# Deeper software skew of the attention pair pipeline across all five engines, with split context operands double-buffered inside the second weight half and the transposed probabilities moved to other PSUM banks

A Trainium2 kernel in raw Bass, reviewed for correctness before it was run.

## The reference

~~~python
import numpy as np
import jax
import jax.numpy as jnp
def _softmax(x, axis=-1):
    return jax.nn.softmax(x, axis=axis)
def _gelu(x):
    return jax.nn.gelu(x, approximate=True)
def _silu(x):
    return jax.nn.silu(x)
def _sigmoid(x):
    return jax.nn.sigmoid(x)
def _layernorm(x, axis=-1, eps=1e-05):
    m = jnp.mean(x, axis=axis, keepdims=True)
    v = jnp.var(x, axis=axis, keepdims=True)
    return (x - m) / jnp.sqrt(v + eps)
def _scatter_add(tgt, idx, src, axis=0):
    return tgt.at[idx].add(src)
def _segment_sum(src, seg, n):
    return jax.ops.segment_sum(src, seg, n)
kernel_name = 'mk_xattn_ffn_d1_seqx_r4_c1189e'
def setup_inputs(seed: int=0):
    np.random.seed(seed)
    _w = jnp.asarray
    def _rec_inputs():
        import jax
        import jax.numpy as jnp
        _rk = jax.random.key(seed)
        x = -0.0003929 + 0.9999 * jax.random.normal(jax.random.fold_in(_rk, 1), (16, 112, 256), jnp.float32)
        _lenS = 112 - jax.random.randint(jax.random.fold_in(_rk, 7), (16,), 0, max(1, 112 // 4) + 1, jnp.int32)
        _lenS2 = 375 - jax.random.randint(jax.random.fold_in(_rk, 8), (16,), 0, max(1, 375 // 4) + 1, jnp.int32)
        _ctx_1024P = jax.random.normal(jax.random.fold_in(_rk, 11), (16, 16, 256), jnp.float32)
        _ctx_1024c = jax.random.dirichlet(jax.random.fold_in(_rk, 511), 0.3 * jnp.ones((16,), jnp.float32), (16, 375))
        _ctx_1024t = jnp.einsum('bsk,bkd->bsd', _ctx_1024c, _ctx_1024P)
        _ctx_1024t = _ctx_1024t * jax.lax.rsqrt(jnp.mean(jnp.square(_ctx_1024t)) + 1e-12) * 0.953939
        ctx_1024 = 2.81802e-05 + 1.00001 * (_ctx_1024t + 0.3 * jax.random.normal(jax.random.fold_in(_rk, 611), (16, 375, 256), jnp.float32))
        return (x, ctx_1024)
    x, ctx_1024 = _rec_inputs()
    def _L0_xattn_setup():
        import jax, jax.numpy as jnp
        import numpy as np
        DIM = 256
        B, TQ, TK = (8, 512, 512)
        key = jax.random.key(seed)
        ks = jax.random.split(key, 8)
        s = 1.0 / np.sqrt(DIM)
        return {'texto': jax.random.normal(ks[0], (B, TQ, DIM), dtype=jnp.float32), 'imagen': jax.random.normal(ks[1], (B, TK, DIM), dtype=jnp.float32), 'Wq': jax.random.normal(ks[2], (DIM, DIM), dtype=jnp.float32) * s, 'bq': jnp.zeros((DIM,), dtype=jnp.float32), 'Wk': jax.random.normal(ks[3], (DIM, DIM), dtype=jnp.float32) * s, 'bk': jnp.zeros((DIM,), dtype=jnp.float32), 'Wv': jax.random.normal(ks[4], (DIM, DIM), dtype=jnp.float32) * s, 'bv': jnp.zeros((DIM,), dtype=jnp.float32)}
    _L0_xattn_all = _L0_xattn_setup()
    _L0_xattn_in = {k: v for k, v in _L0_xattn_all.items() if k in ('Wq', 'bq', 'Wk', 'bk', 'Wv', 'bv')}
    del _L0_xattn_all
    def _L0_ffn_setup():
        import jax, jax.numpy as jnp
        import numpy as np
        B, S, H = (2, 256, 256)
        E, F = (8, 1024)
        GATE_TEMP = 0.1
        key = jax.random.key(seed)
        ks = jax.random.split(key, 6)
        s_h = 1.0 / np.sqrt(H)
        s_f = 1.0 / np.sqrt(F)
        return {'hidden_states': jax.random.normal(ks[0], (B, S, H), dtype=jnp.float32), 'w_router': jax.random.normal(ks[1], (H, E), dtype=jnp.float32) * s_h, 'w_gating': jax.random.normal(ks[2], (H, E), dtype=jnp.float32) * s_h, 'w_gate': jax.random.normal(ks[3], (E, H, F), dtype=jnp.float32) * s_h, 'w_up': jax.random.normal(ks[4], (E, H, F), dtype=jnp.float32) * s_h, 'w_down': jax.random.normal(ks[5], (E, F, H), dtype=jnp.float32) * s_f}
    _L0_ffn_all = _L0_ffn_setup()
    _L0_ffn_in = {k: v for k, v in _L0_ffn_all.items() if k in ('w_router', 'w_gating', 'w_gate', 'w_up', 'w_down')}
    del _L0_ffn_all
    return {'x': x, 'ctx_1024': ctx_1024, 'L0_xattn_Wq': _L0_xattn_in['Wq'], 'L0_xattn_bq': _L0_xattn_in['bq'], 'L0_xattn_Wk': _L0_xattn_in['Wk'], 'L0_xattn_bk': _L0_xattn_in['bk'], 'L0_xattn_Wv': _L0_xattn_in['Wv'], 'L0_xattn_bv': _L0_xattn_in['bv'], 'L0_ffn_w_router': _L0_ffn_in['w_router'], 'L0_ffn_w_gating': _L0_ffn_in['w_gating'], 'L0_ffn_w_gate': _L0_ffn_in['w_gate'], 'L0_ffn_w_up': _L0_ffn_in['w_up'], 'L0_ffn_w_down': _L0_ffn_in['w_down']}
def reference(x, ctx_1024, L0_xattn_Wq, L0_xattn_bq, L0_xattn_Wk, L0_xattn_bk, L0_xattn_Wv, L0_xattn_bv, L0_ffn_w_router, L0_ffn_w_gating, L0_ffn_w_gate, L0_ffn_w_up, L0_ffn_w_down):
    import jax
    import jax.numpy as jnp
    def _L0_xattn_ref(texto, imagen, Wq, bq, Wk, bk, Wv, bv):
        import jax, jax.numpy as jnp
        import numpy as np
        DIM = 256
        B, TQ, TK = (8, 512, 512)
        q = texto @ Wq + bq
        k = imagen @ Wk + bk
        v = imagen @ Wv + bv
        scale = 1.0 / jnp.sqrt(jnp.asarray(texto.shape[-1], dtype=q.dtype))
        scores = jnp.einsum('bqd,bkd->bqk', q, k) * scale
        attn = jax.nn.softmax(scores, axis=-1)
        return jnp.einsum('bqk,bkd->bqd', attn, v)
    def _L0_ffn_ref(hidden_states, w_router, w_gating, w_gate, w_up, w_down):
        import jax, jax.numpy as jnp
        import numpy as np
        B, S, H = (2, 256, 256)
        E, F = (8, 1024)
        GATE_TEMP = 0.1
        x = hidden_states
        router_probs = jax.nn.softmax(jnp.einsum('bsh,he->bse', x, w_router), axis=-1)
        gate_weights = jax.nn.softmax(jnp.einsum('bsh,he->bse', x, w_gating) / GATE_TEMP, axis=-1)
        g = jnp.einsum('bsh,ehf->ebsf', x, w_gate)
        u = jnp.einsum('bsh,ehf->ebsf', x, w_up)
        h = jax.nn.silu(g) * u
        expert_out = jnp.einsum('ebsf,efh->ebsh', h, w_down)
        cw = router_probs * gate_weights
        cw = cw / (jnp.sum(cw, axis=-1, keepdims=True) + 1e-09)
        out = jnp.einsum('ebsh,bse->bsh', expert_out, cw)
        return out
    x = x + _L0_xattn_ref(_layernorm(x, axis=-1), ctx_1024, L0_xattn_Wq, L0_xattn_bq, L0_xattn_Wk, L0_xattn_bk, L0_xattn_Wv, L0_xattn_bv)
    x = x + _L0_ffn_ref(_layernorm(x, axis=-1), L0_ffn_w_router, L0_ffn_w_gating, L0_ffn_w_gate, L0_ffn_w_up, L0_ffn_w_down)
    return x
_drawn_inputs = setup_inputs
def setup_inputs(seed=0):
    import zlib
    import numpy as np
    out = dict(_drawn_inputs(seed))
    spreads = {'L0_xattn_bq': (0.0, 0.312), 'L0_xattn_bk': (0.0, 0.8), 'L0_xattn_bv': (0.0, 0.1)}
    factors = {}
    for name, (base, spread) in spreads.items():
        noise = np.random.default_rng([zlib.crc32(name.encode()), seed]).standard_normal(out[name].shape)
        drawn = base * np.exp(spread * noise) if base else spread * noise
        out[name] = jnp.asarray(drawn.astype(out[name].dtype))
    for name, factor in factors.items():
        out[name] = (out[name] * factor).astype(out[name].dtype)
    return out
~~~

## The kernel before

This version passed the check below.

Parts that the change does not touch are left out, as marked.

~~~python
import concourse.bass as bass
from concourse import mybir
from contextlib import ExitStack
def xattn_ffn_kernel(nc, x, ctx, wq, bq, wk, bk, wv, bv, w_router, w_gating, w_gate, w_up, w_down, out):
    fp32, fp32r = mybir.dt.float32, mybir.dt.float32r
    ALU, ACT, AX = mybir.AluOpType, mybir.ActivationFunctionType, mybir.AxisListType
    B, TQ, D = x.shape
    TK = ctx.shape[1]
    E, _, F = w_gate.shape
    P = 128
    DK = D // P
    KT = 3
    KP = TK // KT
    SK = TK + TK % 2
    PAIRS = B // 2
    TP = 2 * TQ
    T = B * TQ
    CH = 4
    TC = T // CH
    BC = B // CH
    HALVES = 2
    FH = F // HALVES
    FT = FH // P
    STEPS = HALVES * CH * FT
    LAG = 2
    HS = 4
    SCALE = float(D) ** -0.5
    EPS = 1e-5
    TEMP = 0.1
    DMA = 16
# ... lines 31 to 36 left out
    cw_dram = nc.dram_tensor("cw_dram", (E, T), fp32).ap()
    es = ExitStack()
    with es:
        def sb(name, shape, dt=fp32):
            return es.enter_context(nc.sbuf_tensor(name, shape, dt))
        def sem(name):
            return es.enter_context(nc.semaphore(name))
        def at_least(engine, semaphore, count):
            if not isinstance(count, int) or count > 0:
                engine.wait_ge(semaphore, count)
# ... lines 47 to 61 left out
        wr_raw = sb("wr_raw", [P, DK, 2 * E])
        wr_hi = sb("wr_hi", [P, DK, 2 * E], fp32r)
        wr_lo = sb("wr_lo", [P, DK, 2 * E], fp32r)
        xs = sb("xs", [TQ, B, D])
        h_in_hi = sb("h_in_hi", [P, DK, T], fp32r)
        h_in_lo = sb("h_in_lo", [P, DK, T], fp32r)
        w_raw = sb("w_raw", [P, 3, DK * FH])
        w_hi = sb("w_hi", [P, HALVES, 3, DK * FH], fp32r)
        w_lo = sb("w_lo", [P, HALVES, 3, DK * FH], fp32r)
        cn_hi = sb("cn_hi", [KP, 2, KT, D], fp32r)
        cn_lo = sb("cn_lo", [KP, 2, KT, D], fp32r)
        ct_hi = sb("ct_hi", [P, 2, DK, SK], fp32r)
        ct_lo = sb("ct_lo", [P, 2, DK, SK], fp32r)
        xt_hi = sb("xt_hi", [P, DK, TP], fp32r)
        xt_lo = sb("xt_lo", [P, DK, TP], fp32r)
        q_hi = sb("q_hi", [P, DK, TP], fp32r)
        q_lo = sb("q_lo", [P, DK, TP], fp32r)
        pt_hi = sb("pt_hi", [KP, 2, KT, TQ], fp32r)
        pt_lo = sb("pt_lo", [KP, 2, KT, TQ], fp32r)
        st_hi = sb("st_hi", [P, DK, TP], fp32r)
        st_lo = sb("st_lo", [P, DK, TP], fp32r)
        bn1 = sb("bn1", [TQ, 2, 6])
        mv1 = sb("mv1", [TQ, 2, 2])
        var1 = sb("var1", [TQ, 2])
        rstd1 = sb("rstd1", [TQ, 2])
        bn2 = sb("bn2", [TQ, 2, 6])
        mv2 = sb("mv2", [TQ, 2, 2])
# ... lines 89 to 125 left out
        wqk_raw = [w_raw[:, 0, i * DK * D:(i + 1) * DK * D].rearrange("p (k n) -> p k n", k=DK) for i in range(2)]
        wv_raw = w_raw[:, 1, 0:DK * D].rearrange("p (k n) -> p k n", k=DK)
        act = sb("act", [P, 2, TC])
        hid = sb("hid", [P, 2, TC])
        ps = es.enter_context(nc.psum_tensor("ps", [P, 8, 512], fp32))
        ps_x = ps[:, 0, 0:DK * TP].rearrange("p (k t) -> p k t", k=DK)
        ps_qb = ps[0:TQ, 0, DK * TP:DK * TP + 4].rearrange("p (b n) -> p b n", b=2)
        ps_c = ps[:, 1:3, 0:TK]
        ps_s = [ps[0:TQ, 3 + b, 0:SK] for b in range(2)]
        ps_p = [ps[0:KP, 3 + b, 0:KT * TQ].rearrange("p (t q) -> p t q", t=KT) for b in range(2)]
        ps_a = ps[0:TQ, 5, :].rearrange("p (b n) -> p b n", b=2)
        ps_at = ps[:, 5, 0:DK * TP].rearrange("p (k t) -> p k t", k=DK)
        ps_o = ps[0:TQ, 6, :].rearrange("p (b n) -> p b n", b=2)
        ps_x2 = ps[:, 7, 0:DK * TP].rearrange("p (k t) -> p k t", k=DK)
        ps_l = ps[0:TQ, 7, DK * TP:DK * TP + 4 * E].rearrange("p (b n) -> p b n", b=2)
        ps_wt = [ps[:, 1 + i, :].rearrange("p (k n) -> p k n", k=DK) for i in range(2)]
        ps_m = ps[:, 3, :].rearrange("p (k n) -> p k n", k=DK)
        ps_b = ps[:, 4, 0:8]
        ps_g = [ps[:, i, 0:TC] for i in range(2)]
        ps_u = [ps[:, 2 + i, 0:TC] for i in range(2)]
        ps_d = [ps[:, 4 + 2 * i:6 + 2 * i, 0:TC] for i in range(2)]
        ps_cw = ps[:, 6, 0:TQ]
        x_first, x_rest = sem("x_first"), sem("x_rest")
        weights_in, biases_in, router_in = sem("weights_in"), sem("biases_in"), sem("router_in")
        zeros_set, consts_set = sem("zeros_set"), sem("consts_set")
        wt_ready, wt_hi_done, wt_lo_done = sem("wt_ready"), sem("wt_hi_done"), sem("wt_lo_done")
# ... lines 152 to 161 left out
        stats1_done, xn_done = sem("stats1_done"), sem("xn_done")
        stats2_done, xn2_done = sem("stats2_done"), sem("xn2_done")
        top_done, top_all_done, neg_top_done, mass_inverted = sem("top_done"), sem("top_all_done"), sem("neg_top_done"), sem("mass_inverted")
        x1_done, logits_done = sem("x1_done"), sem("logits_done")
        var1_done, rstd1_done, var2_done, rstd2_done = sem("var1_done"), sem("rstd1_done"), sem("var2_done"), sem("rstd2_done")
        bv_added, cn_hi_done, cn_lo_done = sem("bv_added"), sem("cn_hi_done"), sem("cn_lo_done")
        ctx_in, h_in_done = sem("ctx_in"), sem("h_in_done")
        cw_step, lg_exp, cw_ready, cw_rows_ready, cw_rows_done, cw_stored = (
            sem(n) for n in ("cw_step", "lg_exp", "cw_ready", "cw_rows_ready", "cw_rows_done", "cw_stored"))
        cw_in = [sem(f"cw_in{c}") for c in range(CH)]
        w_in, w_hi_done, w_done = sem("w_in"), sem("w_hi_done"), sem("w_done")
        gate_ready, up_ready, down_ready = sem("gate_ready"), sem("up_ready"), sem("down_ready")
        act_done, hid_done, hid_hi_done, hid_lo_done = sem("act_done"), sem("hid_done"), sem("hid_hi_done"), sem("hid_lo_done")
        part_done, acc_done = sem("part_done"), sem("acc_done")
        y_ready, y_done, stored = sem("y_ready"), sem("y_done"), sem("stored")
        def three(w_high, w_low, m_high, m_low):
            return [(w_high, m_high), (w_high, m_low), (w_low, m_high)]
        def accumulate(dst, passes, first=True, last=True):
            for i, (w, m) in enumerate(passes):
                ins = nc.tensor.matmul(dst, w, m, start=first and i == 0, stop=last and i == len(passes) - 1)
            return ins
        def low(dst, src, high):
            return nc.vector.tensor_tensor(dst, src, high.bitcast(fp32), ALU.subtract)
        def half_weights(parts, half):
            gate = parts[:, half, 0, :].rearrange("p (k f) -> p k f", k=DK)
            up = parts[:, half, 1, :].rearrange("p (k f) -> p k f", k=DK)
            down = parts[:, half, 2, :].rearrange("p (t d) -> p t d", t=FT)
            return gate, up, down
        pieces = [(i, slice(j * 512, (j + 1) * 512)) for i in range(3) for j in range(DK * FH // 512)]
        block = es.enter_context(nc.Block())
        @block.sync
        def _(sp):
            sp.dma_start(xs[:, 0:2, :], x_v[:, 0:2, :]).then_inc(x_first, DMA)
            sp.dma_start(ctx_raw, ctx_v[0]).then_inc(ctx_in, DMA)
            for src, dst in ((wq, wqk_raw[0]), (wk, wqk_raw[1]), (wv, wv_raw)):
                sp.dma_start(dst, src.rearrange("(k p) n -> p k n", p=P)).then_inc(weights_in, DMA)
            with nc.allow_non_contiguous_dma("a few short rows"):
                for src, dst in ((bq, bq_sb), (bk, bk_sb)):
                    sp.dma_start(dst[:], src.rearrange("(k p) -> p k", p=P)).then_inc(biases_in, DMA)
                sp.dma_start(bv_all, bv[None, :].broadcast_to((TQ, D))).then_inc(biases_in, DMA)
                sp.dma_start(wr_raw[:, :, 0:E], w_router.rearrange("(k p) n -> p k n", p=P)).then_inc(router_in, DMA)
                sp.dma_start(wr_raw[:, :, E:2 * E], w_gating.rearrange("(k p) n -> p k n", p=P)).then_inc(router_in, DMA)
            sp.dma_start(xs[:, 2:B, :], x_v[:, 2:B, :]).then_inc(x_rest, DMA)
            def load_ctx(p):
                sp.wait_ge(ct_ready, 2 * p)
                sp.wait_ge(cn_lo_done, 2 * p)
                sp.dma_start(ctx_raw, ctx_v[p]).then_inc(ctx_in, DMA)
            def keep_input(p):
                sp.wait_ge(st_hi_done, p + 1)
                sp.wait_ge(st_lo_done, p + 1)
                sp.dma_start(h_in_hi[:, :, bass.ds(p * TP, TP)].bitcast(fp32), st_hi[:, :, :].bitcast(fp32)).then_inc(h_in_done, DMA)
                sp.dma_start(h_in_lo[:, :, bass.ds(p * TP, TP)].bitcast(fp32), st_lo[:, :, :].bitcast(fp32)).then_inc(h_in_done, DMA)
            def load_weights(e, half):
                at_least(sp, w_done, 2 * e + half)
                for i, v in enumerate((gate_v, up_v)):
                    sp.dma_start(w_raw[:, i, :].rearrange("p (k f) -> p k f", k=DK), v[e, half]).then_inc(w_in, DMA)
                sp.dma_start(w_raw[:, 2, :].rearrange("p (t d) -> p t d", t=FT), down_v[e, half]).then_inc(w_in, DMA)
            def load_cw(e, c):
                sp.dma_start(cw_all[:, c * TC:(c + 1) * TC],
                             cw_dram[e, c * TC:(c + 1) * TC][None, :].broadcast_to((P, TC))).then_inc(cw_in[c], DMA)
            load_ctx(1)
            sp.wait_ge(wt_ready, 2)
            sp.wait_ge(wv_lo_done, 1)
            load_weights(0, 0)
            load_ctx(2)
            with sp.Fori(1, PAIRS - 2) as p:
                keep_input(p - 1)
                load_ctx(p + 2)
            load_weights(0, 1)
            for p in range(PAIRS - 3, PAIRS):
                keep_input(p)
            sp.wait_ge(cw_rows_done, 1)
            sp.dma_start(cw_dram.rearrange("e (b t) -> (e b) t", t=TQ), cw_rows[:, :]).then_inc(cw_stored, DMA)
            sp.wait_ge(cw_stored, DMA)
            for c in range(CH):
                load_cw(0, c)
            with sp.Fori(0, E - 1) as e:
                load_weights(e + 1, 0)
                load_weights(e + 1, 1)
# ... lines 241 to 248 left out
        def _(pool):
            nc.gpsimd.memset(ident[:], 0.0).then_inc(zeros_set, 1)
            nc.gpsimd.memset(eps_c[:], EPS)
            nc.gpsimd.memset(power_c[:], -0.5)
            nc.gpsimd.memset(ones[:], 1.0)
            if SK > TK:
                for t in (ct_hi, ct_lo):
                    nc.gpsimd.memset(t[:, :, :, TK:SK].bitcast(fp32), 0.0)
            pool.wait_ge(zeros_set, 1)
            nc.gpsimd.affine_select(out=ident[:], in_=ident[:], compare_op=ALU.not_equal, fill=1.0, base=0,
                                    pattern=[[-1, P]], channel_multiplier=1).then_inc(consts_set, 1)
            pool.wait_ge(consts_set, 1)
            def reciprocal_root(mv, var, root, p, ready, var_sem, done):
                pool.wait_ge(ready, p + 1)
                nc.gpsimd.tensor_tensor(var[:], mv[:, :, 1], eps_c[:], ALU.add).then_inc(var_sem, 1)
                pool.wait_ge(var_sem, p + 1)
                nc.gpsimd.tensor_tensor(root[:], var[:], power_c[:], ALU.pow).then_inc(done, 1)
            def low_ctx(p):
                for b in range(2):
                    pool.wait_ge(cn_hi_done, 2 * p + b + 1)
                    nc.gpsimd.tensor_tensor(cn_lo[:, b, :, :], ctx_raw[:, b, :].rearrange("p (t d) -> p t d", t=KT),
                                            cn_hi[:, b, :, :].bitcast(fp32), ALU.subtract).then_inc(cn_lo_done, 1)
            def add_bv(p):
                pool.wait_ge(xn_done, p + 1)
                for b in range(2):
                    rows = xs[:, bass.ds(2 * p + b, 1), :]
                    ins = nc.gpsimd.tensor_tensor(rows, rows, bv_all[:, None, :], ALU.add)
                ins.then_inc(bv_added, 1)
            def low_weights(e, half):
                n = 2 * e + half
                pool.wait_ge(w_hi_done, n + 1)
                for i, s in pieces:
                    ins = nc.gpsimd.tensor_tensor(w_lo[:, half, i, s], w_raw[:, i, s], w_hi[:, half, i, s].bitcast(fp32), ALU.subtract)
                ins.then_inc(w_done, 1)
            reciprocal_root(mv1, var1, rstd1, 0, stats1_done, var1_done, rstd1_done)
            low_ctx(0)
            pool.wait_ge(biases_in, 3 * DMA)
            add_bv(0)
            def pair(p):
                reciprocal_root(mv1, var1, rstd1, p + 1, stats1_done, var1_done, rstd1_done)
                add_bv(p + 1)
                low_ctx(p + 1)
                reciprocal_root(mv2, var2, rstd2, p, stats2_done, var2_done, rstd2_done)
            pair(0)
            low_weights(0, 0)
            with pool.Fori(1, PAIRS - 1) as p:
                pair(p)
            low_weights(0, 1)
            reciprocal_root(mv2, var2, rstd2, PAIRS - 1, stats2_done, var2_done, rstd2_done)
            def add_part(k, c):
                pool.wait_ge(part_done, k + 1)
                at_least(pool, acc_done, k - 2 * CH + 1)
                a = acc[:, :, c * TC:(c + 1) * TC]
                nc.gpsimd.tensor_tensor(a, a, part[:, c % 2, :, :], ALU.add).then_inc(acc_done, 1)
            def expert(e, first=False, last=False):
                if not first:
                    add_part(2 * CH * e - 1, CH - 1)
                    low_weights(e, 1)
                    for c in range(CH):
                        add_part(2 * CH * e + c, c)
                if not last:
                    low_weights(e + 1, 0)
                for c in range(CH if last else CH - 1):
# ... lines 312 to 317 left out
        def _(sc):
            for i, hi in enumerate((wqt_hi, wkt_hi)):
                sc.wait_ge(wt_ready, i + 1)
                nc.scalar.copy(hi, ps_wt[i]).then_inc(wt_hi_done, 1)
            sc.wait_ge(weights_in, 3 * DMA)
            nc.scalar.copy(wv_hi[:], wv_raw).then_inc(wv_hi_done, 1)
            sc.wait_ge(router_in, 2 * DMA)
            nc.scalar.copy(wr_hi[:], wr_raw[:]).then_inc(wv_hi_done, 1)
            sc.wait_ge(m_ready, 1)
            nc.scalar.mul(m_hi[:], ps_m, SCALE).then_inc(m_hi_done, 1)
            def xt_high(p):
                sc.wait_ge(xt_ready, p + 1)
                nc.scalar.copy(xt_hi[:], ps_x).then_inc(xt_hi_done, 1)
            def ct_high(p, b):
                sc.wait_ge(ct_ready, 2 * p + b + 1)
                nc.scalar.copy(ct_hi[:, b, :, 0:TK], ps_c).then_inc(ct_hi_done, 1)
            def q_high(p):
                sc.wait_ge(q_ready, p + 1)
                for j in range(DK):
                    ins = nc.scalar.activation(q_hi[:, j, :], ps_x[:, j, :], ACT.Identity, bias=qbias[:, j:j + 1])
                ins.then_inc(q_hi_done, 1)
            def exponentials(p):
                sc.wait_ge(neg_top_done, p + 1)
                for b in range(2):
                    nc.scalar.activation(probs[:, b, :], ps_s[b][:, 0:TK], ACT.Exp, bias=neg_top[:, b:b + 1],
                                         accum_out=mass[:, b:b + 1]).then_inc(probs_done, 1)
            def pt_high(p, b):
                sc.wait_ge(pt_ready, 2 * p + b + 1)
                nc.scalar.copy(pt_hi[:, b, :, :], ps_p[b]).then_inc(pt_hi_done, 1)
            def normalise(p):
                sc.wait_ge(mix_ready, p + 1)
                sc.wait_ge(mass_inverted, p + 1)
                for b in range(2):
                    ins = nc.scalar.activation(mix[:, b, :], ps_a[:, b, :], ACT.Identity, scale=inv_mass[:, b:b + 1])
                ins.then_inc(mix_done, 1)
            def at_high(p):
                sc.wait_ge(at_ready, p + 1)
                nc.scalar.copy(at_hi, ps_at).then_inc(at_hi_done, 1)
            def st_high(p):
                sc.wait_ge(x2t_ready, p + 1)
                at_least(sc, h_in_done, 2 * DMA * p)
                nc.scalar.copy(st_hi[:], ps_x2).then_inc(st_hi_done, 1)
            def cn_high(p):
                sc.wait_ge(ctx_in, DMA * (p + 1))
                at_least(sc, mix_ready, p)
                for b in range(2):
                    nc.scalar.copy(cn_hi[:, b, :, :], ctx_raw[:, b, :].rearrange("p (t d) -> p t d", t=KT)).then_inc(cn_hi_done, 1)
            def high_weights(e, half):
                n = 2 * e + half
                sc.wait_ge(w_in, 3 * DMA * (n + 1))
                at_least(sc, down_ready, CH * (n - 1))
                for i, s in pieces:
                    ins = nc.scalar.copy(w_hi[:, half, i, s], w_raw[:, i, s])
                ins.then_inc(w_hi_done, 1)
            cn_high(0)
            xt_high(0)
            ct_high(0, 0)
            ct_high(0, 1)
            sc.wait_ge(vb_done, 1)
            q_high(0)
            def pair(p, first=False, last=False):
                exponentials(p)
                if not last:
                    xt_high(p + 1)
                    ct_high(p + 1, 0)
                pt_high(p, 0)
                pt_high(p, 1)
                if not last:
                    ct_high(p + 1, 1)
                normalise(p)
                if not last:
                    cn_high(p + 1)
                    q_high(p + 1)
                at_high(p)
                if not first:
                    st_high(p - 1)
            pair(0, first=True)
            high_weights(0, 0)
            with sc.Fori(1, PAIRS - 1) as p:
                pair(p)
            high_weights(0, 1)
            pair(PAIRS - 1, last=True)
            st_high(PAIRS - 1)
            sc.wait_ge(cw_step, 2)
            lgv = lg[:, :, :].rearrange("p (b two) e -> p b two e", two=2)
            nc.scalar.activation(lgv[:, :, 0, :], lgv[:, :, 0, :], ACT.Exp)
            nc.scalar.activation(lgv[:, :, 1, :], lgv[:, :, 1, :], ACT.Exp, scale=1.0 / TEMP).then_inc(lg_exp, 1)
            def expert(e, first=False, last=False):
                for s in range(STEPS):
                    n = STEPS * e + s
                    if s == LAG and not first:
                        high_weights(e, 1)
                    if s == STEPS // 2 + LAG and not last:
                        high_weights(e + 1, 0)
                    sc.wait_ge(gate_ready, n + 1)
                    at_least(sc, hid_done, n - 1)
                    nc.scalar.activation(act[:, s % 2, :], ps_g[s % 2], ACT.Silu).then_inc(act_done, 1)
                    sc.wait_ge(hid_done, n + 1)
                    nc.scalar.copy(hs[:, 0, s % HS, :], hid[:, s % 2, :]).then_inc(hid_hi_done, 1)
            expert(0, first=True)
            with sc.Fori(1, E - 1) as e:
# ... lines 419 to 421 left out
        def _(ve):
            def stats1(p):
                for b in range(2):
                    ins = nc.vector.bn_stats(bn1[:, b, :], xs[:, bass.ds(2 * p + b, 1), :])
                nc.vector.drain()
                for b in range(2):
                    ins = nc.vector.bn_aggr(mv1[:, b, :], bn1[:, b, :])
                ins.then_inc(stats1_done, 1)
            def norm1(p):
                ve.wait_ge(rstd1_done, p + 1)
                for b in range(2):
                    ins = nc.vector.tensor_scalar(xn[:, b, :], xs[:, bass.ds(2 * p + b, 1), :], mv1[:, b, 0:1], rstd1[:, b:b + 1],
# ... lines 434 to 441 left out
            def q_low(p):
                ve.wait_ge(q_hi_done, p + 1)
                nc.vector.tensor_reduce(q_bk[:], ps_qb, AX.X, ALU.add)
                for j in range(DK):
                    ins = nc.vector.scalar_tensor_tensor(q_lo[:, j, :], ps_x[:, j, :], qbias[:, j:j + 1],
                                                         q_hi[:, j, :].bitcast(fp32), ALU.add, ALU.subtract)
                ins.then_inc(q_lo_done, 1)
            def maxima(p):
                for b in range(2):
                    ve.wait_ge(scores_ready, 2 * p + b + 1)
                    ins = nc.vector.tensor_reduce(top[:, b:b + 1], ps_s[b][:, 0:TK], AX.X, ALU.max)
                ins.then_inc(top_done, 1)
                ve.wait_ge(top_done, p + 1)
                nc.vector.scalar_tensor_tensor(top_all[:], q_bk[:], c0[:, 0:1], top[:], ALU.add, ALU.add).then_inc(top_all_done, 1)
                ve.wait_ge(top_all_done, p + 1)
                nc.vector.scalar_tensor_tensor(neg_top[:], q_bk[:], c0[:, 0:1], top_all[:], ALU.add, ALU.subtract).then_inc(neg_top_done, 1)
            def pt_low(p, b):
                ve.wait_ge(pt_hi_done, 2 * p + b + 1)
                low(pt_lo[:, b, :, :], ps_p[b], pt_hi[:, b, :, :]).then_inc(pt_lo_done, 1)
            def invert_mass(p):
                ve.wait_ge(probs_done, 2 * p + 2)
                nc.vector.reciprocal(inv_mass[:], mass[:]).then_inc(mass_inverted, 1)
            def at_low(p):
                ve.wait_ge(at_hi_done, p + 1)
                low(at_lo, ps_at, at_hi).then_inc(at_lo_done, 1)
            def st_low(p):
                ve.wait_ge(st_hi_done, p + 1)
                low(st_lo[:], ps_x2, st_hi[:]).then_inc(st_lo_done, 1)
            def residual1(p):
                ve.wait_ge(o_ready, p + 1)
                ve.wait_ge(bv_added, p + 1)
                rows = xs[:, bass.ds(2 * p, 2), :]
                nc.vector.tensor_tensor(rows, rows, ps_o, ALU.add).then_inc(x1_done, 1)
                nc.vector.drain()
                for b in range(2):
                    ins = nc.vector.bn_stats(bn2[:, b, :], xs[:, bass.ds(2 * p + b, 1), :])
                nc.vector.drain()
                for b in range(2):
                    ins = nc.vector.bn_aggr(mv2[:, b, :], bn2[:, b, :])
                ins.then_inc(stats2_done, 1)
            def norm2(p):
                ve.wait_ge(rstd2_done, p + 1)
                for b in range(2):
                    ins = nc.vector.tensor_scalar(xn2[:, b, :], xs[:, bass.ds(2 * p + b, 1), :], mv2[:, b, 0:1], rstd2[:, b:b + 1],
                                                  ALU.subtract, ALU.mult)
                ins.then_inc(xn2_done, 1)
            def keep_logits(p):
                ve.wait_ge(logits_ready, p + 1)
                nc.vector.tensor_copy(logits[:, bass.ds(2 * p, 2), :], ps_l).then_inc(logits_done, 1)
            ve.wait_ge(x_first, DMA)
            stats1(0)
            ve.wait_ge(biases_in, 3 * DMA)
            nc.vector.tensor_tensor(bqk_prod[:], bq_sb[:], bk_sb[:], ALU.mult).then_inc(prod_done, 1)
            norm1(0)
# ... lines 496 to 501 left out
            ve.wait_ge(m_hi_done, 1)
            nc.vector.scalar_tensor_tensor(m_lo[:], ps_m, SCALE, m_hi[:].bitcast(fp32), ALU.mult, ALU.subtract).then_inc(m_lo_done, 1)
            ve.wait_ge(vb_ready, 1)
            nc.vector.tensor_scalar(qbias[:], ps_b[:, 0:DK], SCALE, None, ALU.mult)
            nc.vector.tensor_scalar(c0[:], ps_b[0:TQ, 2 * DK:2 * DK + 1], SCALE, None, ALU.mult)
            nc.vector.tensor_scalar(v_raw[:], ps_b[:, DK:2 * DK], SCALE, None, ALU.mult).then_inc(vb_raw, 1)
            ve.wait_ge(vb_raw, 1)
            nc.vector.tensor_copy(v_split[:, :, 0], v_raw[:]).then_inc(vb_hi, 1)
            ve.wait_ge(vb_hi, 1)
            low(v_split[:, :, 1], v_raw[:], v_split[:, :, 0]).then_inc(vb_done, 1)
            xt_low(0)
            ct_low(0, 0)
            ct_low(0, 1)
            q_low(0)
            ve.wait_ge(x_rest, DMA)
            def pair(p, first=False, last=False):
                if not last:
                    stats1(p + 1)
                if not first:
                    norm2(p - 1)
                ve.wait_ge(q_lo_done, p + 1)
                maxima(p)
                if not last:
                    norm1(p + 1)
                    xt_low(p + 1)
                    ct_low(p + 1, 0)
                pt_low(p, 0)
                pt_low(p, 1)
                if not last:
                    ct_low(p + 1, 1)
                invert_mass(p)
                if not last:
                    q_low(p + 1)
                at_low(p)
                if not first:
                    st_low(p - 1)
                residual1(p)
                if not first:
                    keep_logits(p - 1)
            pair(0, first=True)
            with ve.Fori(1, PAIRS - 1) as p:
                pair(p)
            pair(PAIRS - 1, last=True)
            norm2(PAIRS - 1)
            st_low(PAIRS - 1)
            keep_logits(PAIRS - 1)
            lv = logits[:, :, :].rearrange("p b (two e) -> p (b two) e", two=2)
            ve.wait_ge(logits_done, PAIRS)
            nc.vector.tensor_reduce(lg_top[:], lv, AX.X, ALU.max).then_inc(cw_step, 1)
            ve.wait_ge(cw_step, 1)
            nc.vector.tensor_tensor(lg[:], lv, lg_top[:, :, None].broadcast_to((TQ, 2 * B, E)), ALU.subtract).then_inc(cw_step, 1)
            ve.wait_ge(lg_exp, 1)
            nc.vector.tensor_reduce(lg_sum[:], lg[:], AX.X, ALU.add).then_inc(cw_step, 1)
            ve.wait_ge(cw_step, 3)
            nc.vector.reciprocal(lg_top[:], lg_sum[:]).then_inc(cw_step, 1)
# ... lines 557 to 568 left out
            nc.vector.tensor_tensor(cw_t[:, :, :].rearrange("p e b -> p b e"), cw[:],
                                    lg_sum[:, 0:B, None].broadcast_to((TQ, B, E)), ALU.mult).then_inc(cw_ready, 1)
            def expert(e, first=False, last=False):
                for s in range(STEPS + (LAG if last else 0)):
                    n = STEPS * e + s
# ... lines 574 to 598 left out
            for b in range(B):
                ve.wait_ge(y_ready, b + 1)
                nc.vector.tensor_tensor(xs[:, b, :], xs[:, b, :], ps[0:TQ, b % 4, 0:D], ALU.add).then_inc(y_done, 1)
        @block.tensor
        def _(pe):
# ... lines 604 to 617 left out
            def queries(p):
                pe.wait_ge(xt_lo_done, p + 1)
                for j in range(DK):
                    cols = slice(j * P, (j + 1) * P)
                    accumulate(ps_x[:, j, :], [t for k in range(DK) for t in
                                               three(m_hi[:, k, cols], m_lo[:, k, cols], xt_hi[:, k, :], xt_lo[:, k, :])])
                for b in range(2):
                    rows = slice(b * TQ, (b + 1) * TQ)
                    ins = accumulate(ps_qb[:, b, :], [(xt[:, k, rows], v_split[:, k, :]) for k in range(DK) for xt in (xt_hi, xt_lo)])
                ins.then_inc(q_ready, 1)
            def scores(p, b):
                if b == 0:
                    pe.wait_ge(q_lo_done, p + 1)
                pe.wait_ge(ct_lo_done, 2 * p + b + 1)
                rows = slice(b * TQ, (b + 1) * TQ)
                accumulate(ps_s[b], [t for k in range(DK) for t in
                                     three(q_hi[:, k, rows], q_lo[:, k, rows], ct_hi[:, b, k, :], ct_lo[:, b, k, :])]).then_inc(scores_ready, 1)
            def transpose_probs(p, b):
                pe.wait_ge(probs_done, 2 * p + b + 1)
                for t in range(KT):
                    ins = nc.tensor.transpose(ps_p[b][:, t, :], probs[:, b, t * KP:(t + 1) * KP], ident[0:TQ, 0:TQ])
                ins.then_inc(pt_ready, 1)
            def mix_ctx(p):
                for b in range(2):
                    pe.wait_ge(pt_lo_done, 2 * p + b + 1)
                    pe.wait_ge(cn_lo_done, 2 * p + b + 1)
                    ins = accumulate(ps_a[:, b, :], [x for t in range(KT) for x in
                                                     three(pt_hi[:, b, t, :], pt_lo[:, b, t, :], cn_hi[:, b, t, :], cn_lo[:, b, t, :])])
                ins.then_inc(mix_ready, 1)
            def transpose_mix(p):
                pe.wait_ge(mix_done, p + 1)
                for b in range(2):
                    for k in range(DK):
                        ins = nc.tensor.transpose(ps_at[:, k, b * TQ:(b + 1) * TQ], mix[:, b, k * P:(k + 1) * P], ident[0:TQ, 0:TQ])
                ins.then_inc(at_ready, 1)
            def values(p):
                pe.wait_ge(at_lo_done, p + 1)
                at_least(pe, x1_done, p)
                for b in range(2):
                    rows = slice(b * TQ, (b + 1) * TQ)
                    ins = accumulate(ps_o[:, b, :], [t for k in range(DK) for t in
                                                     three(at_hi[:, k, rows], at_lo[:, k, rows], wv_hi[:, k, :], wv_lo[:, k, :])])
                ins.then_inc(o_ready, 1)
            def transpose_norm2(p):
                pe.wait_ge(xn2_done, p + 1)
                at_least(pe, logits_done, p)
                for b in range(2):
                    for k in range(DK):
                        ins = nc.tensor.transpose(ps_x2[:, k, b * TQ:(b + 1) * TQ], xn2[:, b, k * P:(k + 1) * P], ident[0:TQ, 0:TQ])
                ins.then_inc(x2t_ready, 1)
            def route(p):
                pe.wait_ge(st_lo_done, p + 1)
                for b in range(2):
# ... lines 671 to 683 left out
            for it in range(DK):
                cols = slice(it * P, (it + 1) * P)
                ins = accumulate(ps_m[:, it, :], [t for et in range(DK) for t in
                                                  three(wqt_hi[:, et, cols], wqt_lo[:, et, cols], wkt_hi[:, et, :], wkt_lo[:, et, :])])
            ins.then_inc(m_ready, 1)
            transpose_ctx(0, 0)
            pe.wait_ge(prod_done, 1)
            for i, (hi, lo, bias) in enumerate(((wkt_hi, wkt_lo, bq_sb), (wqt_hi, wqt_lo, bk_sb))):
                for j in range(DK):
                    cols = slice(j * P, (j + 1) * P)
                    accumulate(ps_b[:, i * DK + j:i * DK + j + 1],
                               [(w[:, et, cols].bitcast(fp32), bias[:, et:et + 1]) for et in range(DK) for w in (hi, lo)])
            accumulate(ps_b[0:TQ, 2 * DK:2 * DK + 1], [(ones[:], bqk_prod[:, et:et + 1]) for et in range(DK)]).then_inc(vb_ready, 1)
            transpose_ctx(0, 1)
            pe.wait_ge(m_lo_done, 1)
            pe.wait_ge(vb_done, 1)
            queries(0)
            def pair(p, first=False, last=False):
                scores(p, 0)
                scores(p, 1)
                if not last:
                    transpose_norm(p + 1)
                    transpose_ctx(p + 1, 0)
                transpose_probs(p, 0)
                transpose_probs(p, 1)
                if not last:
                    transpose_ctx(p + 1, 1)
                mix_ctx(p)
                if not last:
                    queries(p + 1)
                transpose_mix(p)
                if not first:
                    transpose_norm2(p - 1)
                values(p)
                if not first:
                    route(p - 1)
            pe.wait_ge(wv_lo_done, 2)
            pair(0, first=True)
            with pe.Fori(1, PAIRS - 1) as p:
                pair(p)
            pair(PAIRS - 1, last=True)
            transpose_norm2(PAIRS - 1)
            route(PAIRS - 1)
            pe.wait_ge(logits_done, PAIRS)
            def expert(e, first=False, last=False):
                for s in range(STEPS + (LAG if last else 0)):
                    n = STEPS * e + s
                    if s < STEPS:
                        half, c, f = s // (CH * FT), s // FT % CH, s % FT
                        gate_hi, up_hi, _ = half_weights(w_hi, half)
                        gate_lo, up_lo, _ = half_weights(w_lo, half)
                        cols, toks = slice(f * P, (f + 1) * P), slice(c * TC, (c + 1) * TC)
                        if s % (CH * FT) == 0:
                            pe.wait_ge(w_done, 2 * e + half + 1)
                        if first and half == 0 and f == 0:
                            pe.wait_ge(h_in_done, 2 * DMA * PAIRS // CH * (c + 1))
                        at_least(pe, act_done, n - 1)
                        accumulate(ps_g[s % 2], [t for k in range(DK) for t in
# ... lines 742 to 779 left out
_INS = ['x', 'ctx_1024', 'L0_xattn_Wq', 'L0_xattn_bq', 'L0_xattn_Wk', 'L0_xattn_bk', 'L0_xattn_Wv', 'L0_xattn_bv',
        'L0_ffn_w_router', 'L0_ffn_w_gating', 'L0_ffn_w_gate', 'L0_ffn_w_up', 'L0_ffn_w_down']
def kernel(**inputs):
# ... lines 783 to 788 left out
    for name in _INS:
        a = _np.ascontiguousarray(inputs[name])
        arrays[f"in_{name}"] = a
        args.append(nc.dram_tensor(f"in_{name}", a.shape, _mybir.dt.from_np(a.dtype), kind="ExternalInput").ap())
    shape = tuple(inputs['x'].shape)
    args.append(nc.dram_tensor("out_dram", shape, _mybir.dt.from_np(_np.dtype('float32')), kind="ExternalOutput").ap())
# ... lines 795 to 797 left out
~~~

## The change

The change delays the second half of each attention pair (probability transposes, context mix, value projection, second norm, router) by one or two trips. The tensor engine can then work on scores and queries of later pairs while the softmax of an earlier one finishes. To allow this, `cn_hi` and `cn_lo` get two slots indexed by `p % 2`, laid over the second half of `w_hi` and `w_lo`, which the expert phase needs only later. `ps_p` moves from the score banks 3 and 4 to banks 5 and 6, and an `inside(p)` guard replaces the first/last flags, so one `pair(p)` body serves prologue, loop and epilogue.

~~~diff
--- before.py
+++ after.py
@@ -67,10 +67,10 @@
         h_in_lo = sb("h_in_lo", [P, DK, T], fp32r)
         w_raw = sb("w_raw", [P, 3, DK * FH])
         w_hi = sb("w_hi", [P, HALVES, 3, DK * FH], fp32r)
         w_lo = sb("w_lo", [P, HALVES, 3, DK * FH], fp32r)
-        cn_hi = sb("cn_hi", [KP, 2, KT, D], fp32r)
-        cn_lo = sb("cn_lo", [KP, 2, KT, D], fp32r)
+        cn_hi, cn_lo = [w[0:KP, HALVES - 1, :, :].rearrange("p a n -> p (a n)")[:, 0:4 * KT * D]
+                        .rearrange("p (s b t d) -> p s b t d", s=2, b=2, t=KT) for w in (w_hi, w_lo)]
         ct_hi = sb("ct_hi", [P, 2, DK, SK], fp32r)
         ct_lo = sb("ct_lo", [P, 2, DK, SK], fp32r)
         xt_hi = sb("xt_hi", [P, DK, TP], fp32r)
         xt_lo = sb("xt_lo", [P, DK, TP], fp32r)
@@ -131,9 +131,9 @@
         ps_x = ps[:, 0, 0:DK * TP].rearrange("p (k t) -> p k t", k=DK)
         ps_qb = ps[0:TQ, 0, DK * TP:DK * TP + 4].rearrange("p (b n) -> p b n", b=2)
         ps_c = ps[:, 1:3, 0:TK]
         ps_s = [ps[0:TQ, 3 + b, 0:SK] for b in range(2)]
-        ps_p = [ps[0:KP, 3 + b, 0:KT * TQ].rearrange("p (t q) -> p t q", t=KT) for b in range(2)]
+        ps_p = [ps[0:KP, 5 + b, 0:KT * TQ].rearrange("p (t q) -> p t q", t=KT) for b in range(2)]
         ps_a = ps[0:TQ, 5, :].rearrange("p (b n) -> p b n", b=2)
         ps_at = ps[:, 5, 0:DK * TP].rearrange("p (k t) -> p k t", k=DK)
         ps_o = ps[0:TQ, 6, :].rearrange("p (b n) -> p b n", b=2)
         ps_x2 = ps[:, 7, 0:DK * TP].rearrange("p (k t) -> p k t", k=DK)
@@ -173,8 +173,10 @@
         gate_ready, up_ready, down_ready = sem("gate_ready"), sem("up_ready"), sem("down_ready")
         act_done, hid_done, hid_hi_done, hid_lo_done = sem("act_done"), sem("hid_done"), sem("hid_hi_done"), sem("hid_lo_done")
         part_done, acc_done = sem("part_done"), sem("acc_done")
         y_ready, y_done, stored = sem("y_ready"), sem("y_done"), sem("stored")
+        def inside(p):
+            return not isinstance(p, int) or 0 <= p < PAIRS
         def three(w_high, w_low, m_high, m_low):
             return [(w_high, m_high), (w_high, m_low), (w_low, m_high)]
         def accumulate(dst, passes, first=True, last=True):
             for i, (w, m) in enumerate(passes):
@@ -223,13 +225,14 @@
             sp.wait_ge(wt_ready, 2)
             sp.wait_ge(wv_lo_done, 1)
             load_weights(0, 0)
             load_ctx(2)
-            with sp.Fori(1, PAIRS - 2) as p:
-                keep_input(p - 1)
+            load_ctx(3)
+            with sp.Fori(2, PAIRS - 2) as p:
+                keep_input(p - 2)
                 load_ctx(p + 2)
             load_weights(0, 1)
-            for p in range(PAIRS - 3, PAIRS):
+            for p in range(PAIRS - 4, PAIRS):
                 keep_input(p)
             sp.wait_ge(cw_rows_done, 1)
             sp.dma_start(cw_dram.rearrange("e (b t) -> (e b) t", t=TQ), cw_rows[:, :]).then_inc(cw_stored, DMA)
             sp.wait_ge(cw_stored, DMA)
@@ -265,10 +268,10 @@
                 nc.gpsimd.tensor_tensor(root[:], var[:], power_c[:], ALU.pow).then_inc(done, 1)
             def low_ctx(p):
                 for b in range(2):
                     pool.wait_ge(cn_hi_done, 2 * p + b + 1)
-                    nc.gpsimd.tensor_tensor(cn_lo[:, b, :, :], ctx_raw[:, b, :].rearrange("p (t d) -> p t d", t=KT),
-                                            cn_hi[:, b, :, :].bitcast(fp32), ALU.subtract).then_inc(cn_lo_done, 1)
+                    nc.gpsimd.tensor_tensor(cn_lo[:, bass.ds(p % 2, 1), b, :, :], ctx_raw[:, b, :].rearrange("p (s t d) -> p s t d", s=1, t=KT),
+                                            cn_hi[:, bass.ds(p % 2, 1), b, :, :].bitcast(fp32), ALU.subtract).then_inc(cn_lo_done, 1)
             def add_bv(p):
                 pool.wait_ge(xn_done, p + 1)
                 for b in range(2):
                     rows = xs[:, bass.ds(2 * p + b, 1), :]
@@ -279,23 +282,31 @@
                 pool.wait_ge(w_hi_done, n + 1)
                 for i, s in pieces:
                     ins = nc.gpsimd.tensor_tensor(w_lo[:, half, i, s], w_raw[:, i, s], w_hi[:, half, i, s].bitcast(fp32), ALU.subtract)
                 ins.then_inc(w_done, 1)
-            reciprocal_root(mv1, var1, rstd1, 0, stats1_done, var1_done, rstd1_done)
-            low_ctx(0)
-            pool.wait_ge(biases_in, 3 * DMA)
-            add_bv(0)
             def pair(p):
-                reciprocal_root(mv1, var1, rstd1, p + 1, stats1_done, var1_done, rstd1_done)
-                add_bv(p + 1)
-                low_ctx(p + 1)
-                reciprocal_root(mv2, var2, rstd2, p, stats2_done, var2_done, rstd2_done)
+                if inside(p + 1):
+                    low_ctx(p + 1)
+                if inside(p - 1):
+                    reciprocal_root(mv2, var2, rstd2, p - 1, stats2_done, var2_done, rstd2_done)
+                if inside(p + 2):
+                    reciprocal_root(mv1, var1, rstd1, p + 2, stats1_done, var1_done, rstd1_done)
+                    add_bv(p + 2)
+            for p in range(2):
+                reciprocal_root(mv1, var1, rstd1, p, stats1_done, var1_done, rstd1_done)
+                if p == 0:
+                    pool.wait_ge(biases_in, 3 * DMA)
+                add_bv(p)
+                if p == 0:
+                    low_ctx(0)
             pair(0)
+            pair(1)
             low_weights(0, 0)
-            with pool.Fori(1, PAIRS - 1) as p:
+            with pool.Fori(2, PAIRS - 2) as p:
+                pair(p)
+            for p in range(PAIRS - 2, PAIRS + 1):
                 pair(p)
             low_weights(0, 1)
-            reciprocal_root(mv2, var2, rstd2, PAIRS - 1, stats2_done, var2_done, rstd2_done)
             def add_part(k, c):
                 pool.wait_ge(part_done, k + 1)
                 at_least(pool, acc_done, k - 2 * CH + 1)
                 a = acc[:, :, c * TC:(c + 1) * TC]
@@ -358,11 +369,12 @@
                 at_least(sc, h_in_done, 2 * DMA * p)
                 nc.scalar.copy(st_hi[:], ps_x2).then_inc(st_hi_done, 1)
             def cn_high(p):
                 sc.wait_ge(ctx_in, DMA * (p + 1))
-                at_least(sc, mix_ready, p)
-                for b in range(2):
-                    nc.scalar.copy(cn_hi[:, b, :, :], ctx_raw[:, b, :].rearrange("p (t d) -> p t d", t=KT)).then_inc(cn_hi_done, 1)
+                at_least(sc, mix_ready, p - 1)
+                for b in range(2):
+                    nc.scalar.copy(cn_hi[:, bass.ds(p % 2, 1), b, :, :],
+                                   ctx_raw[:, b, :].rearrange("p (s t d) -> p s t d", s=1, t=KT)).then_inc(cn_hi_done, 1)
             def high_weights(e, half):
                 n = 2 * e + half
                 sc.wait_ge(w_in, 3 * DMA * (n + 1))
                 at_least(sc, down_ready, CH * (n - 1))
@@ -374,31 +386,36 @@
             ct_high(0, 0)
             ct_high(0, 1)
             sc.wait_ge(vb_done, 1)
             q_high(0)
-            def pair(p, first=False, last=False):
-                exponentials(p)
-                if not last:
+            def pair(p):
+                if inside(p - 1):
+                    pt_high(p - 1, 0)
+                    pt_high(p - 1, 1)
+                if inside(p):
+                    exponentials(p)
+                if inside(p + 1):
                     xt_high(p + 1)
                     ct_high(p + 1, 0)
-                pt_high(p, 0)
-                pt_high(p, 1)
-                if not last:
+                if inside(p - 1):
+                    normalise(p - 1)
+                if inside(p - 2):
+                    st_high(p - 2)
+                if inside(p + 1):
                     ct_high(p + 1, 1)
-                normalise(p)
-                if not last:
+                if inside(p - 1):
+                    at_high(p - 1)
+                if inside(p + 1):
                     cn_high(p + 1)
                     q_high(p + 1)
-                at_high(p)
-                if not first:
-                    st_high(p - 1)
-            pair(0, first=True)
+            pair(0)
+            pair(1)
             high_weights(0, 0)
-            with sc.Fori(1, PAIRS - 1) as p:
+            with sc.Fori(2, PAIRS - 2) as p:
+                pair(p)
+            for p in range(PAIRS - 2, PAIRS + 2):
                 pair(p)
             high_weights(0, 1)
-            pair(PAIRS - 1, last=True)
-            st_high(PAIRS - 1)
             sc.wait_ge(cw_step, 2)
             lgv = lg[:, :, :].rearrange("p (b two) e -> p b two e", two=2)
             nc.scalar.activation(lgv[:, :, 0, :], lgv[:, :, 0, :], ACT.Exp)
             nc.scalar.activation(lgv[:, :, 1, :], lgv[:, :, 1, :], ACT.Exp, scale=1.0 / TEMP).then_inc(lg_exp, 1)
@@ -450,8 +467,9 @@
                 for b in range(2):
                     ve.wait_ge(scores_ready, 2 * p + b + 1)
                     ins = nc.vector.tensor_reduce(top[:, b:b + 1], ps_s[b][:, 0:TK], AX.X, ALU.max)
                 ins.then_inc(top_done, 1)
+                ve.wait_ge(q_lo_done, p + 1)
                 ve.wait_ge(top_done, p + 1)
                 nc.vector.scalar_tensor_tensor(top_all[:], q_bk[:], c0[:, 0:1], top[:], ALU.add, ALU.add).then_inc(top_all_done, 1)
                 ve.wait_ge(top_all_done, p + 1)
                 nc.vector.scalar_tensor_tensor(neg_top[:], q_bk[:], c0[:, 0:1], top_all[:], ALU.add, ALU.subtract).then_inc(neg_top_done, 1)
@@ -513,39 +531,44 @@
             ct_low(0, 0)
             ct_low(0, 1)
             q_low(0)
             ve.wait_ge(x_rest, DMA)
-            def pair(p, first=False, last=False):
-                if not last:
-                    stats1(p + 1)
-                if not first:
-                    norm2(p - 1)
-                ve.wait_ge(q_lo_done, p + 1)
-                maxima(p)
-                if not last:
-                    norm1(p + 1)
+            stats1(1)
+            norm1(1)
+            def pair(p):
+                if inside(p - 1):
+                    invert_mass(p - 1)
+                    pt_low(p - 1, 0)
+                    pt_low(p - 1, 1)
+                if inside(p):
+                    maxima(p)
+                if inside(p + 1):
                     xt_low(p + 1)
                     ct_low(p + 1, 0)
-                pt_low(p, 0)
-                pt_low(p, 1)
-                if not last:
+                if inside(p - 2):
+                    st_low(p - 2)
+                if inside(p + 1):
                     ct_low(p + 1, 1)
-                invert_mass(p)
-                if not last:
+                if inside(p - 1):
+                    at_low(p - 1)
+                if inside(p + 1):
                     q_low(p + 1)
-                at_low(p)
-                if not first:
-                    st_low(p - 1)
-                residual1(p)
-                if not first:
-                    keep_logits(p - 1)
-            pair(0, first=True)
-            with ve.Fori(1, PAIRS - 1) as p:
+                if inside(p - 1):
+                    residual1(p - 1)
+                if inside(p + 2):
+                    stats1(p + 2)
+                if inside(p - 1):
+                    norm2(p - 1)
+                if inside(p + 2):
+                    norm1(p + 2)
+                if inside(p - 2):
+                    keep_logits(p - 2)
+            pair(0)
+            pair(1)
+            with ve.Fori(2, PAIRS - 2) as p:
                 pair(p)
-            pair(PAIRS - 1, last=True)
-            norm2(PAIRS - 1)
-            st_low(PAIRS - 1)
-            keep_logits(PAIRS - 1)
+            for p in range(PAIRS - 2, PAIRS + 2):
+                pair(p)
             lv = logits[:, :, :].rearrange("p b (two e) -> p (b two) e", two=2)
             ve.wait_ge(logits_done, PAIRS)
             nc.vector.tensor_reduce(lg_top[:], lv, AX.X, ALU.max).then_inc(cw_step, 1)
             ve.wait_ge(cw_step, 1)
@@ -633,17 +656,19 @@
                 accumulate(ps_s[b], [t for k in range(DK) for t in
                                      three(q_hi[:, k, rows], q_lo[:, k, rows], ct_hi[:, b, k, :], ct_lo[:, b, k, :])]).then_inc(scores_ready, 1)
             def transpose_probs(p, b):
                 pe.wait_ge(probs_done, 2 * p + b + 1)
+                if b == 1:
+                    at_least(pe, x1_done, p)
                 for t in range(KT):
                     ins = nc.tensor.transpose(ps_p[b][:, t, :], probs[:, b, t * KP:(t + 1) * KP], ident[0:TQ, 0:TQ])
                 ins.then_inc(pt_ready, 1)
             def mix_ctx(p):
                 for b in range(2):
                     pe.wait_ge(pt_lo_done, 2 * p + b + 1)
                     pe.wait_ge(cn_lo_done, 2 * p + b + 1)
                     ins = accumulate(ps_a[:, b, :], [x for t in range(KT) for x in
-                                                     three(pt_hi[:, b, t, :], pt_lo[:, b, t, :], cn_hi[:, b, t, :], cn_lo[:, b, t, :])])
+                                                     three(pt_hi[:, b, t, :], pt_lo[:, b, t, :], cn_hi[:, p % 2, b, t, :], cn_lo[:, p % 2, b, t, :])])
                 ins.then_inc(mix_ready, 1)
             def transpose_mix(p):
                 pe.wait_ge(mix_done, p + 1)
                 for b in range(2):
@@ -651,9 +676,8 @@
                         ins = nc.tensor.transpose(ps_at[:, k, b * TQ:(b + 1) * TQ], mix[:, b, k * P:(k + 1) * P], ident[0:TQ, 0:TQ])
                 ins.then_inc(at_ready, 1)
             def values(p):
                 pe.wait_ge(at_lo_done, p + 1)
-                at_least(pe, x1_done, p)
                 for b in range(2):
                     rows = slice(b * TQ, (b + 1) * TQ)
                     ins = accumulate(ps_o[:, b, :], [t for k in range(DK) for t in
                                                      three(at_hi[:, k, rows], at_lo[:, k, rows], wv_hi[:, k, :], wv_lo[:, k, :])])
@@ -697,34 +721,39 @@
             transpose_ctx(0, 1)
             pe.wait_ge(m_lo_done, 1)
             pe.wait_ge(vb_done, 1)
             queries(0)
-            def pair(p, first=False, last=False):
-                scores(p, 0)
-                scores(p, 1)
-                if not last:
+            def pair(p):
+                if inside(p - 1):
+                    transpose_probs(p - 1, 0)
+                    transpose_probs(p - 1, 1)
+                if inside(p):
+                    scores(p, 0)
+                    scores(p, 1)
+                if inside(p + 1):
                     transpose_norm(p + 1)
                     transpose_ctx(p + 1, 0)
-                transpose_probs(p, 0)
-                transpose_probs(p, 1)
-                if not last:
+                if inside(p - 1):
+                    mix_ctx(p - 1)
+                if inside(p - 2):
+                    transpose_norm2(p - 2)
+                if inside(p + 1):
                     transpose_ctx(p + 1, 1)
-                mix_ctx(p)
-                if not last:
+                if inside(p - 1):
+                    transpose_mix(p - 1)
+                if inside(p + 1):
                     queries(p + 1)
-                transpose_mix(p)
-                if not first:
-                    transpose_norm2(p - 1)
-                values(p)
-                if not first:
-                    route(p - 1)
+                if inside(p - 1):
+                    values(p - 1)
+                if inside(p - 2):
+                    route(p - 2)
             pe.wait_ge(wv_lo_done, 2)
-            pair(0, first=True)
-            with pe.Fori(1, PAIRS - 1) as p:
+            pair(0)
+            pair(1)
+            with pe.Fori(2, PAIRS - 2) as p:
                 pair(p)
-            pair(PAIRS - 1, last=True)
-            transpose_norm2(PAIRS - 1)
-            route(PAIRS - 1)
+            for p in range(PAIRS - 2, PAIRS + 2):
+                pair(p)
             pe.wait_ge(logits_done, PAIRS)
             def expert(e, first=False, last=False):
                 for s in range(STEPS + (LAG if last else 0)):
                     n = STEPS * e + s
~~~

## The check

The check is the build for the chip, then a run in the instruction-level simulator with its race detector on. The run must end, and the outputs must be finite and agree with the reference within bounds. The ways it can end:

A. it passes
B. a data race: two accesses to the same memory (SBUF, PSUM or DRAM) that nothing orders, a PSUM bank conflict among them
C. a semaphore race: a wait that different increments can meet, or an increment or clear that is not ordered with a wait and can change what the wait sees
D. deadlock or hang: instructions wait on each other for ever, whether the build finds the cycle, the simulator stops, or the run times out
E. NaN or inf turns up in an output or on the way
F. wrong values: finite, but they differ from the reference by more than the check allows
G. a read of memory that was never written or still holds another tile's data, or an access out of bounds
H. the build refuses the kernel: no space, an operand or instruction that the hardware rules do not allow, or a check of the builder such as low-precision accumulation
I. the chip stops the program with an error

## The review, before the run

Sizes: PAIRS=8, TQ=112, KP=125, KT=3, D=256. Skewed stages use p-1 and p-2; prefetch uses p+1 and p+2.

**Trip counts.** PE, Scalar and Vector run pairs 0, 1, loop 2..5, then 6..9. Pool runs 0, 1, loop 2..5, then 6..8. Inside the loop p-2 ≥ 0 and p+2 ≤ 7, so `inside` returning True for a symbolic p is right. Each stage covers 0..7 exactly once: `values(p - 1)` over p=1..8, `route(p - 2)` over 2..9, `stats1`/`norm1` 0 and 1 in the prologue plus p+2 for 0..5. SP loads contexts 0..3, then 4..7 in the loop; `keep_input` covers 0..3, then 4..7.

**cn slots.** 2·2·3·256 = 3072 columns, exactly the 3·1024 of one weight half. `cn_high(p+1)` overwrites the slot of p-1 after `at_least(sc, mix_ready, p - 1)`, which is `mix_ready` ≥ p, so `mix_ctx(p-1)` has finished. Pool's write of `cn_lo` follows through `cn_hi_done`. Writer and reader parities agree.

**cn against weights.** `high_weights(0, 1)` comes after all scalar pairs. `normalise(7)` has then waited for `mix_ready` 8. `low_weights(0, 1)` waits for `w_hi_done` 2, so it inherits that order.

**Bank 5** (`ps_p[0]`, `ps_a`, `ps_at`). `mix_ctx` waits for `pt_lo_done`. `transpose_mix` waits for `mix_done`. The next `transpose_probs(p, 0)` follows `values(p-1)`, which waited for `at_lo_done`.

**Bank 6** (`ps_p[1]`, `ps_o`). The new `at_least(pe, x1_done, p)` at b == 1 protects the previous `ps_o`. `values(p)` needs no wait of its own, because `mix_ctx(p)` already waited for both `pt_lo_done` counts.

**Banks 3 and 4.** `scores(p+1)` follows both `transpose_probs(p, ·)`, hence `probs_done` 2p+2.

**Bank 7.** Still ordered by `st_lo_done` and `logits_done`.

**Reused SBUF.**
- `probs`: `exponentials(p)` follows `pt_high(p-1, 1)`, hence `pt_ready` 2p.
- `mass`: `invert_mass(p-1)` precedes `maxima(p)`, and `exponentials(p)` waits for `neg_top_done`.
- `neg_top`: `invert_mass(p-1)` waits for `probs_done` 2p before `maxima(p)` rewrites it.
- `inv_mass`: `exponentials(p)` now precedes `normalise(p-1)`, so `probs_done` alone would not protect it. `at_low(p-1)`, earlier on Vector, waits for `at_hi_done`, which follows `normalise(p-1)`.
- `xn`: `norm1(p+2)` follows `xt_low(p+1)`. `xn2`: `norm2(p-1)` follows `st_low(p-2)`.
- `q_bk`: the wait on `q_lo_done` now sits inside `maxima`, before its use.
- `mv1`, `rstd1`, `mv2`, `rstd2`: each rewrite follows the norm that waited for the root.
- `ctx_raw`: `load_ctx` still waits for `ct_ready` and `cn_lo_done`.

**Deadlock.** Within pair p, Vector does `residual1(p-1)` and `stats1(p+2)` before `norm2` and `norm1`; Pool does `low_ctx(p+1)`, root 2, root 1. `cn_high(p+1)` needs only `mix_ready` p and the loaded context, both earlier on PE and SP. `st_high(p-2)` needs `keep_input(p-3)`, which SP does before `load_ctx(p+1)`. `load_ctx(3)` needs only pair 1. No cycle found.

**Uninitialised reads and numerics.** Slots are fully written on 125 partitions. The arithmetic is unchanged, and `w_hi`/`w_lo` are already fp32r.

**Least trust.** The first is `cn_hi[:, p % 2, b, t, :]` in the PE loop: modulo on a loop value and a register-held matmul address are new here. `ctx_v[p]` already indexes by a loop value, so it should build. The second is the omitted view definitions. `at_hi` is used without `[:]`, so it is probably a view. `at_high(p-1)` now runs before `queries(p+1)` finishes, which would matter if that view lay over `xt_hi`. Earlier views over `w_hi` half 1 would matter likewise. Nothing shown says either is so.

Chances: A 0.74, B 0.09, C 0.01, D 0.03, E 0.01, F 0.03, G 0.01, H 0.07, I 0.01.

Forecast: A

## The result

The version passed the check.

## Which parts matter

Each of these was run through the same check:

- the change without its part at lines 269 to 364 (from `nc.gpsimd.tensor_tensor(cn_lo[:, b, :, :], ctx_raw[:, b, :].rearrange(`) of the kernel before: was refused by the build ("AssertionError: tensor_tensor free size mismatch: AP[0] has 1536 elements per partition, AP[1] has 768 elements per partition /   line 815, in kernel: xattn_ffn_kernel(nc, *args) /   line 251, in xattn_ffn_kernel: @block.gpsimd")
- the change without its part at lines 378 to 454 (from `def pair(p, first=False, last=False):`) of the kernel before: deadlocked ("DeadlockException: Deadlock detected! / simulate(): machine quiescent with 22 timeline(s) still parked — deadlock: /   core 0 I-1359: parked on SemWait { wait: SyncWait { sync_type: semaphore, id: 132, ant_name: Some("q_hi_done"), wait_mode: sem_ge_imm, wait_value: Some(2), wait_reg: None }, receive_overhead_ns: 7 }")
- the change without its part at lines 517 to 637 (from `def pair(p, first=False, last=False):`) of the kernel before: deadlocked ("DeadlockException: Deadlock detected! / simulate(): machine quiescent with 32 timeline(s) still parked — deadlock: /   core 0 I-1431: parked on SemWait { wait: SyncWait { sync_type: semaphore, id: 136, ant_name: Some("at_hi_done"), wait_mode: sem_ge_imm, wait_value: Some(1), wait_reg: None }, receive_overhead_ns: 7 }")

## Why

The change holds because each reuse of a buffer stays ordered by a wait, and because the engines' code orders were moved together. The runs with a part left out settle the second point for Scalar and Vector. The first rests on counting from the code.

**Engine order, Scalar.** With the old Scalar `pair` (and without the `q_lo_done` wait inside `maxima`) the run deadlocked. One parked wait is `q_hi_done` ≥ 2.
- That value is the wait in Vector's `q_low(1)`, reached in its `pair(0)`.
- The increment comes from Scalar's `q_high(1)`. In the old `pair(0)` it stands after `normalise(0)`, which waits for `mix_ready` 1.
- PE's new `pair(1)` runs `scores(1, 0)` before `mix_ctx(0)`, and `scores(1, 0)` waits for `q_lo_done` 2 from `q_low(1)`.

The cycle is closed. The new order puts `q_high(p + 1)` in a trip with `normalise(p - 1)`, which removes it.

**Engine order, Vector.** With the old Vector `pair` the run deadlocked with a wait for `at_hi_done` ≥ 1, which is `at_low(0)` in Vector's `pair(0)`.
- Scalar's `at_high(0)` stands in its `pair(1)`, after `exponentials(1)`, which waits for `neg_top_done` 2.
- That comes from `maxima(1)`, which the old Vector code places after `at_low(0)`.

The messages print one parked wait each; the rest of both cycles is counted from the code.

**Slots of `cn_hi` and `cn_lo`.** `cn_high(p + 1)` writes the slot that `mix_ctx(p - 1)` read, and waits for `mix_ready` ≥ p through `at_least(sc, mix_ready, p - 1)`.
- The old offset would demand `mix_ctx(p)`, which PE runs after `scores(p + 1, ·)`. Those scores need `q_high(p + 1)`, which Scalar runs after `cn_high(p + 1)`: a deadlock (not run).
- One less would lose no order (not run): `normalise(p - 1)`, earlier in the same Scalar trip, has already waited for `mix_ready` ≥ p, so the wait in `cn_high` repeats it.
- The old Pool indexing was refused: `cn_lo[:, b, :, :]` then selects a slot and leaves 2·3·256 = 1536 elements against 768.

**Overlay on weight half 1.** `high_weights(0, 1)` now follows Scalar pair 9. `normalise(7)`, in pair 8, has waited for `mix_ready` 8. At its former place before the last pairs it would overwrite live context (not run).

**Bank 5.** `transpose_probs(p, 0)` follows `values(p - 1)`, which waited for `at_lo_done` p. `mix_ctx(p)` at b = 0 waits only for `pt_lo_done` 2p + 1. That is enough, because only `ps_p[0]` lies in bank 5.

**Bank 6.** `at_least(pe, x1_done, p)` holds `ps_p[1]` back until `residual1(p - 1)` has read `ps_o`. `values(p)` could lose its own wait because `transpose_probs(p, 1)`, earlier on PE, now makes it; `ps_p[1]` itself is read before `values(p)` writes, because `mix_ctx(p)` has waited for both `pt_lo_done` counts.

**SP.** `load_ctx(3)` moved ahead of `keep_input(0)`. In the old order it waits behind `st_high(0)`. That needs `transpose_norm2(0)`, which PE's `pair(2)` runs after `transpose_ctx(3, 0)`. The body of `transpose_ctx` is not printed, so this cycle is likely but not run.

**Not settled.** The bank move, the SP reorder, the PE reorder and the new waits were not left out alone. The run with the old Pool order stopped at the build, so that order is not tested either. The Scalar run also lacked the moved `q_lo_done` wait and the Vector run also lacked the `x1_done` wait, but both stopped on the cycles above, so neither wait is tested by itself.

## On a chip

The Trainium skill's PSUM page says the hardware does not arbitrate two engines on one bank and quadrant but reports an error and may return wrong data, so on a chip the sharing of banks 5 and 6 rests on the semaphores and on each engine's code order. Whether the deeper skew saves any time is shown by nothing here.

## The review in hindsight

The forecast was right. What decided it was closing each reuse with a named wait, above all bank 6 ("The new `at_least(pe, x1_done, p)` at b == 1 protects the previous `ps_o`") and the slot rule ("`mix_ready` ≥ p, so `mix_ctx(p-1)` has finished"). The `inv_mass` entry saw that `exponentials(p)` now precedes `normalise(p-1)`, looked for another order and found `at_low(p-1)`.

The deadlock paragraph is the thin part. It ends in "No cycle found" without walking the two loops that the left-out runs exposed: `scores(p + 1, ·)` ahead of `mix_ctx(p)` on PE against `q_high(p + 1)` on Scalar, and `at_low` against `maxima` on Vector with `exponentials` and `at_high` on Scalar. It does note that `cn_high(p+1)` needs only `mix_ready` p, which comes earlier on PE, but not that a wait one step stronger would have closed a cycle, nor that `normalise(p-1)` has already made the same wait. The conclusion was correct, but these orders deserved the "least trust" line as much as the modulo index and the omitted views.

## What to carry to other kernels

When a software pipeline is skewed, list for each engine the code order of waits and increments within a trip, and follow every wait to the engine that feeds it: leaving one engine in the old order deadlocked this kernel twice. Treat a wait's offset as bounded on both sides, since too small a count can expose a slot still being read, unless another wait covers it, and too large a count can wait on work that stands later. When a buffer gains a slot dimension, check every index into it, because an old index can select the wrong dimension; here the build caught it by element count.
